# A change to a kernel

A Trainium2 kernel in Tile for eight cores. Each change is traced through the code before it is run; then its result is given, and at the end why.

## The reference

~~~python
import numpy as np
import jax
import jax.numpy as jnp
def _softmax(x, axis=-1):
    return jax.nn.softmax(x, axis=axis)
def _gelu(x):
    return jax.nn.gelu(x, approximate=True)
def _silu(x):
    return jax.nn.silu(x)
def _sigmoid(x):
    return jax.nn.sigmoid(x)
def _layernorm(x, axis=-1, eps=1e-05):
    m = jnp.mean(x, axis=axis, keepdims=True)
    v = jnp.var(x, axis=axis, keepdims=True)
    return (x - m) / jnp.sqrt(v + eps)
def _scatter_add(tgt, idx, src, axis=0):
    return tgt.at[idx].add(src)
def _segment_sum(src, seg, n):
    return jax.ops.segment_sum(src, seg, n)
kernel_name = 'mk_sandwich_d1_jaxref_r8_e9c993'
def setup_float32(seed: int=0):
    np.random.seed(seed)
    _w = jnp.asarray
    def _L0_attn_setup():
        import jax, jax.numpy as jnp
        import numpy as np
        B, T, C = (2, 256, 128)
        LAT = 32
        N_HEAD = 16
        HEAD_DIM = C // N_HEAD
        SCALE = 1.0 / np.sqrt(HEAD_DIM).astype(np.float32)
        key = jax.random.key(0)
        ks = jax.random.split(key, 9)
        s_in = 0.02
        return {'x': jax.random.normal(ks[0], (B, T, C), dtype=jnp.float32), 'wq_lat': jax.random.normal(ks[1], (C, LAT), dtype=jnp.float32) * s_in, 'wk_lat': jax.random.normal(ks[2], (C, LAT), dtype=jnp.float32) * s_in, 'wv_lat': jax.random.normal(ks[3], (C, LAT), dtype=jnp.float32) * s_in, 'wq_heads': jax.random.normal(ks[4], (LAT, C), dtype=jnp.float32) * s_in, 'wk_heads': jax.random.normal(ks[5], (LAT, C), dtype=jnp.float32) * s_in, 'wv_heads': jax.random.normal(ks[6], (LAT, C), dtype=jnp.float32) * s_in, 'w_proj': jax.random.normal(ks[7], (C, C), dtype=jnp.float32) * s_in, 'b_proj': jnp.zeros((C,), dtype=jnp.float32)}
    _L0_attn_in = _L0_attn_setup()
    def _L0_ffn_setup():
        import jax, jax.numpy as jnp
        import numpy as np
        D = 128
        E = 12
        HS = 2 * D
        HR = 3 * D
        TAU = 1.5
        def _geglu(h):
            a, g = jnp.split(h, 2, axis=-1)
            return a * jax.nn.gelu(g, approximate=False)
        key = jax.random.key(0)
        ks = jax.random.split(key, 12)
        def xavier(k, shape):
            fan_in, fan_out = (shape[-2], shape[-1])
            lim = jnp.sqrt(6.0 / (fan_in + fan_out))
            return jax.random.uniform(k, shape, jnp.float32, -lim, lim)
        x = jax.random.normal(ks[0], (2, 128, D), jnp.float32)
        Ws1 = xavier(ks[1], (D, 2 * HS))
        bs1 = jnp.zeros((2 * HS,), jnp.float32)
        Ws2 = xavier(ks[2], (HS, D))
        bs2 = jnp.zeros((D,), jnp.float32)
        We1 = xavier(ks[3], (E, D, 2 * HR))
        be1 = jnp.zeros((E, 2 * HR), jnp.float32)
        We2 = xavier(ks[4], (E, HR, D))
        be2 = jnp.zeros((E, D), jnp.float32)
        Wr = xavier(ks[5], (D, E))
        br = jnp.zeros((E,), jnp.float32)
        return {'x': x, 'Ws1': Ws1, 'bs1': bs1, 'Ws2': Ws2, 'bs2': bs2, 'We1': We1, 'be1': be1, 'We2': We2, 'be2': be2, 'Wr': Wr, 'br': br}
    _L0_ffn_in = _L0_ffn_setup()
    _d = {'L0_attn_x': _L0_attn_in['x'], 'L0_attn_wq_lat': _L0_attn_in['wq_lat'], 'L0_attn_wk_lat': _L0_attn_in['wk_lat'], 'L0_attn_wv_lat': _L0_attn_in['wv_lat'], 'L0_attn_wq_heads': _L0_attn_in['wq_heads'], 'L0_attn_wk_heads': _L0_attn_in['wk_heads'], 'L0_attn_wv_heads': _L0_attn_in['wv_heads'], 'L0_attn_w_proj': _L0_attn_in['w_proj'], 'L0_attn_b_proj': _L0_attn_in['b_proj'], 'L0_ffn_Ws1': _L0_ffn_in['Ws1'], 'L0_ffn_bs1': _L0_ffn_in['bs1'], 'L0_ffn_Ws2': _L0_ffn_in['Ws2'], 'L0_ffn_bs2': _L0_ffn_in['bs2'], 'L0_ffn_We1': _L0_ffn_in['We1'], 'L0_ffn_be1': _L0_ffn_in['be1'], 'L0_ffn_We2': _L0_ffn_in['We2'], 'L0_ffn_be2': _L0_ffn_in['be2'], 'L0_ffn_Wr': _L0_ffn_in['Wr'], 'L0_ffn_br': _L0_ffn_in['br']}
    _x0 = _d['L0_attn_x']
    _d['L0_attn_x'] = jax.random.normal(jax.random.fold_in(jax.random.key(0), 1), (16, 512, 128), dtype=_x0.dtype)
    del _x0
    return _d
def reference_float32(L0_attn_x, L0_attn_wq_lat, L0_attn_wk_lat, L0_attn_wv_lat, L0_attn_wq_heads, L0_attn_wk_heads, L0_attn_wv_heads, L0_attn_w_proj, L0_attn_b_proj, L0_ffn_Ws1, L0_ffn_bs1, L0_ffn_Ws2, L0_ffn_bs2, L0_ffn_We1, L0_ffn_be1, L0_ffn_We2, L0_ffn_be2, L0_ffn_Wr, L0_ffn_br):
    def _L0_attn_ref(x, wq_lat, wk_lat, wv_lat, wq_heads, wk_heads, wv_heads, w_proj, b_proj):
        import jax, jax.numpy as jnp
        import numpy as np
        B, T, C = (2, 256, 128)
        LAT = 32
        N_HEAD = 16
        HEAD_DIM = C // N_HEAD
        SCALE = 1.0 / np.sqrt(HEAD_DIM).astype(np.float32)
        Bx, Tx, Cx = x.shape
        q = x @ wq_lat @ wq_heads
        k = x @ wk_lat @ wk_heads
        v = x @ wv_lat @ wv_heads
        q = q.reshape(Bx, Tx, N_HEAD, HEAD_DIM).transpose(0, 2, 1, 3)
        k = k.reshape(Bx, Tx, N_HEAD, HEAD_DIM).transpose(0, 2, 1, 3)
        v = v.reshape(Bx, Tx, N_HEAD, HEAD_DIM).transpose(0, 2, 1, 3)
        att = jnp.einsum('bhqd,bhkd->bhqk', q, k) * SCALE
        causal = jnp.tril(jnp.ones((Tx, Tx), dtype=bool))
        att = jnp.where(causal[None, None], att, -jnp.inf)
        att = jax.nn.softmax(att, axis=-1)
        y = jnp.einsum('bhqk,bhkd->bhqd', att, v)
        y = y.transpose(0, 2, 1, 3).reshape(Bx, Tx, Cx)
        return y @ w_proj + b_proj
    def _L0_ffn_ref(x, Ws1, bs1, Ws2, bs2, We1, be1, We2, be2, Wr, br):
        import jax, jax.numpy as jnp
        import numpy as np
        D = 128
        E = 12
        HS = 2 * D
        HR = 3 * D
        TAU = 1.5
        def _geglu(h):
            a, g = jnp.split(h, 2, axis=-1)
            return a * jax.nn.gelu(g, approximate=False)
        B, T, Dm = x.shape
        xf = x.reshape(-1, Dm)
        ys = _geglu(xf @ Ws1 + bs1) @ Ws2 + bs2
        logits = (xf @ Wr + br) / TAU
        top_val, top_idx = jax.lax.top_k(logits, 2)
        top_w = jax.nn.softmax(top_val, axis=-1)
        onehot = jax.nn.one_hot(top_idx, E, dtype=x.dtype)
        w = jnp.einsum('nke,nk->ne', onehot, top_w)
        h = jnp.einsum('nd,edh->enh', xf, We1) + be1[:, None, :]
        act = _geglu(h)
        yE = jnp.einsum('enh,ehd->end', act, We2) + be2[:, None, :]
        yr = jnp.einsum('end,ne->nd', yE, w)
        return (ys + yr).reshape(B, T, Dm)
    x = L0_attn_x
    x = x + _layernorm(_L0_attn_ref(_layernorm(x, axis=-1), L0_attn_wq_lat, L0_attn_wk_lat, L0_attn_wv_lat, L0_attn_wq_heads, L0_attn_wk_heads, L0_attn_wv_heads, L0_attn_w_proj, L0_attn_b_proj), axis=-1)
    x = x + _layernorm(_L0_ffn_ref(_layernorm(x, axis=-1), L0_ffn_Ws1, L0_ffn_bs1, L0_ffn_Ws2, L0_ffn_bs2, L0_ffn_We1, L0_ffn_be1, L0_ffn_We2, L0_ffn_be2, L0_ffn_Wr, L0_ffn_br), axis=-1)
    return x
_drawn_inputs = setup_float32
def setup_float32(seed=0):
    import zlib
    import numpy as np
    out = dict(_drawn_inputs(seed))
    spreads = {'L0_attn_b_proj': (0.0, 0.1),
     'L0_ffn_bs1': (0.0, 0.1),
     'L0_ffn_bs2': (0.0, 0.1),
     'L0_ffn_be1': (0.0, 0.1),
     'L0_ffn_be2': (0.0, 0.1),
     'L0_ffn_br': (0.0, 0.1)}
    factors = {'L0_attn_wq_lat': 8.0,
     'L0_attn_wk_lat': 8.0,
     'L0_attn_wv_lat': 4.041,
     'L0_attn_wq_heads': 8.0,
     'L0_attn_wk_heads': 8.0,
     'L0_attn_wv_heads': 3.88,
     'L0_attn_w_proj': 3.796}
    for name, (base, spread) in spreads.items():
        noise = np.random.default_rng([zlib.crc32(name.encode()), seed]).standard_normal(out[name].shape)
        drawn = base * np.exp(spread * noise) if base else spread * noise
        out[name] = jnp.asarray(drawn.astype(out[name].dtype))
    for name, factor in factors.items():
        out[name] = (out[name] * factor).astype(out[name].dtype)
    return out
def setup_inputs():
    return {k: jnp.asarray(v).astype(jnp.bfloat16) for k, v in setup_float32(0).items()}
def reference(**inputs):
    out = reference_float32(**{k: v.astype(jnp.float32) for k, v in inputs.items()})
    return jax.tree.map(lambda v: v.astype(jnp.bfloat16), out)
~~~

## The kernel

This version passes the check below. Parts that the changes do not touch are left out, as marked.

~~~python
# ... lines 1 to 3 stand in the diff
BF = mybir.dt.bfloat16
F16 = mybir.dt.float16
F32 = mybir.dt.float32
U32 = mybir.dt.uint32
I16 = mybir.dt.int16
ACTF = mybir.ActivationFunctionType
ALU = mybir.AluOpType
AX = mybir.AxisListType
LIM = 60.0
RD = 4
NS = 1024
WIN = [min(512, NS // (r + 1)) for r in range(12)]
CAP = [320, 216, 170, 160, 148, 128, 112, 96, 88, 80, 72, 64]
ES = 768 + 384
ET = mybir.EngineType
def input_shard_spec():
    return {"L0_attn_x": (("core_a", "core_b", "hbm"), None, None)}
def kernel(tc, ins, outs):
    nc = tc.nc
    out = outs[0]
    V, G, S, T = nc.vector, nc.gpsimd, nc.scalar, nc.tensor
    SC = 1.0 / (8.0 ** 0.5)
    EPS = 1e-5
    with tc.sbuf_pool(name="const", bufs=1) as cp, tc.sbuf_pool(name="work", bufs=2) as wp, \
            tc.sbuf_pool(name="pp", bufs=5) as ppool, \
            tc.psum_pool(name="ps_m", bufs=2) as ps_m:
        cm_s, cm_y = tc.psum_pool(name="ps_s", bufs=2), tc.psum_pool(name="ps_y", bufs=1)
        ps_s, ps_y = cm_s.__enter__(), cm_y.__enter__()
        S.preload_act_table_set("natural_log_exp_and_others")
        x = cp.tile([128, 8, 128], BF, name="x")
        lat = cp.tile([128, 96], BF, name="lat")
        hd, hdv = cp.tile([64, 128], BF, name="hd"), cp.tile([32, 128], BF, name="hdv")
# ... lines 36 to 51 left out
        wflat = wall[:].rearrange("p e h -> p (e h)")
        wbr = wp.tile([128, 8, 512], BF, name="Pw")[:].rearrange("p a b -> p (a b)")
        wraw, brow = wbr[:, 0:524], wbr[:, 524:1048]
        bra = wp.tile([128, 4, 2, NS], F16, name="Poh", bufs=1)[:].rearrange("p a b c -> p (a b c)").bitcast(BF)
        brs = [bra[:, 2304 * i:2304 * i + 2304] for i in range(3)] + [wp.tile([128, 8, 512], BF, name="Pw")[:].rearrange("p a b -> p (a b)")[:, 0:2304]]
# ... lines 57 to 63 left out
        ws2 = cp.tile([128, 2, 128], BF, name="ws2")
        nc.sync.dma_start(out=ws2[:], in_=ins["L0_ffn_Ws2"][:, :].rearrange("(k p) d -> p k d", p=128))
        b2 = cp.tile([128, 128], BF, name="b2")
        gT = [cp.tile([128, 512], BF, name=f"gT{b}") for b in range(2)]
# ... lines 68 to 70 left out
        identb = cp.tile([128, 128], BF, name="identb")
# ... lines 72 to 74 left out
        mq = cp.tile([128, 8], F32, name="mq")
        epsc = cp.tile([128, 1], F32, name="epsc")
        nhalf = cp.tile([128, 8], F32, name="nhalf")
        onesj = cp.tile([128, 4, 32], BF, name="onesj")
        wpe = cp.tile([128, 128], BF, name="wpe")
        u32 = lambda ap: ap.bitcast(U32)
        vp, xg = [], []
        for b in range(2):
            vp.append(cp.tile([128, 4, 4, 160], BF, name=f"vp{b}"))
            xg.append(cp.tile([128, NS + 512], F16, name=f"xg{b}"))
        man = tc.manual_schedule(engines={ET.PE, ET.Activation, ET.DVE})
        man.__enter__()
        V.memset(onesj[:], 0.0)
        V.memset(wpe[:], 0.0)
        G.memset(ones[:], 1.0)
        G.affine_select(out=identb[:], in_=ones[:], pattern=[[1, 128]], compare_op=ALU.is_equal, fill=0.0, base=0, channel_multiplier=-1)
# ... lines 91 to 95 left out
        V.tensor_copy(out=ident[:], in_=identb[:])
        V.tensor_reduce(out=mq[:], in_=identb[:].rearrange("p (i j d) -> p j i d", i=2, j=8), axis=AX.XY, op=ALU.add)
        def warm(n):
            pm = ps_m.tile([128, 2, 128], F32, name="pm", tag="m")
            for _ in range(n):
                T.matmul(pm[:], lhsT=wpe[:], rhs=wpe[:].unsqueeze(1).broadcast_to([128, 2, 128]), start=True, stop=True)
        iota12 = cp.tile([128, 12], F32, name="iota12")
        iota_s = cp.tile([128, NS], F16, name="iota_s")
        info0 = cp.tile([128, 4], F32, name="info0")
        eoff = cp.tile([128, 12], F32, name="eoff")
        def late_consts():
            G.memset(u32(b2[:]), 0)
            nc.sync.dma_start(out=b2[0:12, :], in_=ins["L0_ffn_be2"][:, :])
            nc.sync.dma_start(out=b2[12:13, :], in_=one(ins["L0_ffn_bs2"][:]))
            G.memset(u32(brow[96:128]), 0)
            G.memset(u32(vp[1][:].rearrange("p a b c -> p (a b c)")), 0)
            G.affine_select(out=tri[:], in_=ones[:], pattern=[[1, 128]], compare_op=ALU.is_gt, fill=0.0, base=0, channel_multiplier=-1)
            G.iota(iota12[:], pattern=[[1, 12]], base=0, channel_multiplier=0, allow_small_or_imprecise_dtypes=True)
            G.iota(iota_s[:], pattern=[[1, NS]], base=0, channel_multiplier=0, allow_small_or_imprecise_dtypes=True)
            G.iota(info0[:], pattern=[[128, 4]], base=0, channel_multiplier=1, allow_small_or_imprecise_dtypes=True)
# ... lines 116 to 121 stand in the diff
                G.memset(u32(gT[b][:]), 0)
                G.memset(u32(xg[b][:, NS:]), 0)
            for i, t_ in enumerate(brs):
                G.memset(u32(t_[96:128]), 0)
                nc.sync.dma_start(out=t_[0:127].rearrange("p (e h) -> p e h", e=3), in_=ins["L0_ffn_We1"][3 * i:3 * i + 3, 127:128, :].rearrange("e p h -> p e h").broadcast_to([127, 3, 768]))
            for k in range(3):
                nc.sync.dma_start(out=wall[:, :, 768 + 128 * k:896 + 128 * k], in_=ins["L0_ffn_We2"][:, 128 * k:128 * k + 128, :].rearrange("e p d -> p e d"))
        def brow_load():
            nc.sync.dma_start(out=brow[0:127, 0:512], in_=ins["L0_ffn_Ws1"][127:128, :].broadcast_to([127, 512]))
            nc.sync.dma_start(out=brow[0:127, 512:524], in_=ins["L0_ffn_Wr"][127:128, :].broadcast_to([127, 12]))
        ws1 = cp.tile([128, 524], F16, name="ws1")
        wall16 = wflat.bitcast(F16).rearrange("p (e h) -> p e h", e=12)
        def fold_weights():
            V.tensor_tensor(out=ws1[:], in0=wraw, in1=brow, op=ALU.subtract)
            yield
            for i in range(4):
                V.tensor_tensor(out=wall16[:, 3 * i:3 * i + 3, 0:768], in0=wall[:, 3 * i:3 * i + 3, 0:768], in1=brs[i].rearrange("p (e h) -> p e h", e=3), op=ALU.subtract)
                yield
        def drain(g):
            for _ in g:
                pass
        def ln_stats(src, n, tag, act=False):
            st = wp.tile([128, n, 6], F32, name="st", tag="st" + tag)
# ... lines 145 to 150 left out
            if act:
                S.activation(out=rs[:], in_=mv[:, :, 1], func=ACTF.Ln, bias=epsc[:])
                S.activation(out=rs[:], in_=rs[:], func=ACTF.Exp, scale=-0.5)
            else:
                V.tensor_scalar(out=rs[:], in0=mv[:, :, 1], scalar1=EPS, scalar2=None, op0=ALU.add)
                G.tensor_tensor(out=rs[:], in0=rs[:], in1=nhalf[:, 0:n], op=ALU.pow)
            return mv, rs
        def normalized(src, mv, rs, xn, t0, n):
            for t in range(n):
                V.tensor_scalar(out=xn[:, t0 + t, :], in0=src(t), scalar1=mv[:, t, 0:1], scalar2=rs[:, t:t + 1], op0=ALU.subtract, op1=ALU.mult)
        mine = cp.tile([128, 8, 128], BF, name="mine")
# ... lines 162 to 166 left out
            pt = ps_m.tile([96, 128], BF, name="pm", tag="m")
# ... lines 168 to 175 left out
        def qkv(b, h, st):
# ... lines 177 to 183 left out
            pT = ps_m.tile([128, 2, 128], F16, name="pm", tag="m")
# ... lines 185 to 194 left out
            pk = ps_m.tile([128, 512], F32, name="pm", tag="m")
            T.matmul(pk[:, 0:256], lhsT=wqkv[:, 128:256], rhs=xT[:], start=True, stop=True)
            pq = ps_m.tile([128, 512], F32, name="pm", tag="m") if first else pk
            q0 = 0 if first else 256
            T.matmul(pq[:, q0:q0 + 256], lhsT=wqkv[:, 0:128], rhs=xT[:], start=True, stop=True)
            qT = wp.tile([128, 512], F16, name="qT", tag="qT")
# ... lines 201 to 205 left out
            pv = ps_m.tile([128, 2, 128], F32, name="pm", tag="m")
# ... lines 207 to 215 left out
        NG, NA = len(GROUPS), 3
# ... lines 217 to 228 left out
        def softexp(b, st, u):
            segs = GROUPS[u // 2]
            P = ppool.tile([128, 2, 512], BF, name="P")
            S.activation(out=P[:], in_=st.pop(("s", u))[:], func=ACTF.Exp, scale=SC)
            kb = segs[0][1]
            v_ = None
            if kb in (1, 3) and len(segs) == 4:
                v_ = P[:].rearrange("p s (a q) -> p s a q", a=4)
                pat = [[0, 2], [0, 4], [1, 128]]
            elif segs[-1][1] == kb:
                v_ = P[:].rearrange("p s (a q) -> p s a q", a=2)[:, :, :, 0:128]
                pat = [[0, 2], [0, 2], [1, 128]]
            if v_ is not None:
                G.affine_select(out=v_, in_=v_, pattern=pat, compare_op=ALU.is_ge, fill=0.0, base=0, channel_multiplier=-1)
            st["p", u] = P
        def pv_mm(b, st, gi, den):
# ... lines 245 to 247 left out
            dst = st["YD", h]
            first = bool(gi in (0, NA) and not den)
            last = bool(gi in (NA - 1, NG - 1) and den)
            Ps = [st["p", 2 * gi], st["p", 2 * gi + 1]]
            for si, (j, kb, co, q0, n) in enumerate(GROUPS[gi]):
                for i in range(4):
                    lh = onesj[:, j, :] if den else vp[b][:, kb, i, 32 * j:32 * j + 32]
                    T.matmul(dst[32 * i:32 * i + 32, den, q0 - 256 * h:q0 - 256 * h + n], lhsT=lh, rhs=Ps[i % 2][:, i // 2, co:co + n],
                             start=(first and si == 0), stop=(last and si == len(GROUPS[gi]) - 1), tile_position=(0, 32 * i), skip_group_check=True)
        def normalize(b, st, h):
            yd = st["YD", h]
            lnd = wp.tile([128, 256], F32, name="lnd", tag="gel", bufs=3)
            rec = wp.tile([128, 256], F32, name="rec")
            S.activation(out=lnd[:], in_=yd[:, 1, :], func=ACTF.Ln)
            S.activation(out=rec[:], in_=lnd[:], func=ACTF.Exp, scale=-1.0)
            if "MT" not in st:
                G.tensor_tensor(out=lnd[:], in0=lnd[:], in1=lnd[:], op=ALU.mult)
                if b + h == 0:
                    G.tensor_scalar(out=okd[:], in0=lnd[:], scalar1=LIM * LIM, scalar2=None, op0=ALU.is_le)
                else:
                    okn = wp.tile([128, 256], BF, name="okn", tag="gel", bufs=3)
                    G.tensor_scalar(out=okn[:], in0=lnd[:], scalar1=LIM * LIM, scalar2=None, op0=ALU.is_le)
                    G.tensor_tensor(out=okd[:], in0=okd[:], in1=okn[:], op=ALU.mult)
# ... lines 271 to 276 stand in the diff
        nslots = cp.tile([1, 2, 13], F32, name="nslots")
        def check_counts(b, regs):
            n = nslots[:, b]
            G.tensor_copy(out=n[:, 0:12], in_=regs[0:1, 1, :])
            d = wp.tile([1, 12], F32, name="dcount")
            G.tensor_tensor(out=d[:], in0=n[:, 1:13], in1=n[:, 0:12], op=ALU.subtract)
            G.tensor_tensor(out=d[:], in0=d[:], in1=caps[:], op=ALU.subtract)
            G.tensor_scalar(out=okc[:, 256 + 12 * b:268 + 12 * b], in0=d[:], scalar1=0.0, scalar2=128.0, op0=ALU.is_le, op1=ALU.mult)
        def unsafe():
            pz = ps_m.tile([1, 256], F32, name="pm", tag="m")
            T.matmul(pz[:], lhsT=ones[:, 0:1], rhs=okd[:], start=True, stop=True)
            V.tensor_copy(out=okc[:, 0:256], in_=pz[:])
            z = wp.tile([1, 2], F32, name="z")
            V.tensor_reduce(out=z[:, 0:1], in_=okc[:], axis=AX.X, op=ALU.min)
            fl = wp.tile([1, 2], I16, name="fl")
            V.tensor_scalar(out=fl[:, 0:1], in0=z[:, 0:1], scalar1=127.5, scalar2=None, op0=ALU.is_lt)
            _, v_ = nc.values_load_multi_w_load_instructions(fl[0:1, 0:1], engines=[ET.PE, ET.Activation, ET.DVE, ET.Pool, ET.SP], min_val=0, max_val=1,
                                                             skip_runtime_bounds_check_because="a comparison")
            return v_[0]
        def row_max(b, st):
            st["MT"] = wp.tile([128, 512], BF, name="MT", tag="qT")
            for qb in range(4):
                M = wp.tile([128, 128], BF, name="M", tag="Rv", bufs=1)
                V.memset(M[:], 0.0)
                for u in range(8):
                    s_ps = ps_s.tile([128, 2, 512], F32, name="s_ps")
                    for s in range(2):
                        hs = slice(64 * s, 64 * s + 64)
                        T.matmul(s_ps[:, s, :], lhsT=st["qm"][hs, u, 128 * qb:128 * qb + 128], rhs=st["kT"][hs, :], start=True, stop=True, tile_position=(64 * s, 0))
                    sc = wp.tile([128, 8, 512], BF, name="Pw")[:, 0:4, :].rearrange("p a b -> p (a b)").bitcast(F32).rearrange("p (s k) -> p s k", s=2)
                    S.copy(out=sc, in_=s_ps[:])
                    G.affine_select(out=sc, in_=sc, pattern=[[0, 2], [-1, 512]], compare_op=ALU.is_ge, fill=-3e38, base=128 * qb, channel_multiplier=1)
                    V.tensor_reduce(out=M[:, 2 * u:2 * u + 2], in_=sc, axis=AX.X, op=ALU.max)
                pt = ps_m.tile([128, 128], BF, name="pm", tag="m")
                T.transpose(pt[:], M[:], identb[:])
                V.tensor_scalar(out=st["MT"][:, 128 * qb:128 * qb + 128], in0=pt[:], scalar1=-1.0, scalar2=None, op0=ALU.mult)
        wproj, bproj = cp.tile([128, 128], F16, name="wproj"), cp.tile([128, 128], F16, name="bproj")
        def center_proj():
            for raw, dst in ((wraw2, wproj), (braw, bproj)):
                m = wp.tile([128, 1], F32, name="cmean", bufs=2)
# ... lines 317 to 319 left out
        def post(b, st, h):
            yT = st["yT", h]
            pa = ps_m.tile([128, 2, 128], F32, name="pm", tag="m")
# ... lines 323 to 325 left out
            if h == 0:
                st["xn2"] = wp.tile([128, 4, 128], F16, name="xn2")
                st["xT2"] = wp.tile([128, 512], F16, name="xT2")
                st["mx"] = wp.tile([128, 4, 8], F32, name="mx")
# ... lines 330 to 340 left out
            xn2, xT2 = st["xn2"], st["xT2"]
# ... lines 342 to 344 left out
            pT = ps_m.tile([128, 2, 128], F16, name="pm", tag="m")
# ... lines 346 to 349 left out
            pl = ps_m.tile([128, 2, 12], F32, name="pm", tag="m")
            for t in range(2):
                c0 = 256 * h + 128 * t
# ... lines 353 to 355 left out
            mx, ix, sel2, sel = st["mx"], st["ix"], st["sel2"], st["sel"]
            for t in range(2):
                V.max(out=mx[:, 2 * h + t, :], in_=lg[:, t, :])
            for t in range(2):
                V.max_index(out=ix[:, 2 * h + t, :], in_max=mx[:, 2 * h + t, :], in_values=lg[:, t, :])
            ixf = wp.tile([128, 2, 2], F32, name="ixf")
            V.tensor_copy(out=ixf[:], in_=ix[:, hs, 0:2].rearrange("p t k -> p k t"))
            V.tensor_tensor(out=sel2[:, :, hs, :], in0=iota12[:].unsqueeze(1).unsqueeze(1).broadcast_to([128, 2, 2, 12]),
                            in1=ixf[:].unsqueeze(3).broadcast_to([128, 2, 2, 12]), op=ALU.is_equal)
            V.tensor_tensor(out=sel[:, hs, :], in0=sel2[:, 0, hs, :], in1=sel2[:, 1, hs, :], op=ALU.add)
        def route(b, st):
            mx, sel2, sel = st["mx"], st["sel2"], st["sel"]
            pc = ps_m.tile([128, 5, 12], F32, name="pm", tag="m")
            for t in range(4):
                T.matmul(pc[:, t + 1:5, :], lhsT=ones[:], rhs=sel[:, t, :].unsqueeze(1).broadcast_to([128, 4 - t, 12]), start=(t == 0), stop=False, skip_group_check=True)
            T.matmul(pc[:, 0:4, :], lhsT=tri[:], rhs=sel[:], start=False, stop=True, skip_group_check=True)
# ... lines 372 to 374 left out
            V.scalar_tensor_tensor(out=key[:], in0=cnt[:, 4, :], scalar=16.0, in1=iota12[:], op0=ALU.mult, op1=ALU.subtract)
# ... lines 376 to 378 left out
            V.tensor_tensor(out=cm[:, 1], in0=cm[:, 0], in1=cnt[:, 4, :].unsqueeze(1).broadcast_to(q12), op=ALU.mult)
            ro = wp.tile([128, 2, 12], F32, name="ro")
            V.tensor_reduce(out=ro[:], in_=cm[:], axis=AX.X, op=ALU.add)
            posE = wp.tile([128, 4, 12], F32, name="posE")
            V.tensor_tensor(out=posE[:], in0=cnt[:, 0:4, :], in1=ro[:, 1, :].unsqueeze(1).broadcast_to([128, 4, 12]), op=ALU.add)
            pp_ = wp.tile([128, 2, 4, 12], F32, name="pp_")
            V.tensor_tensor(out=pp_[:], in0=sel2[:], in1=posE[:].unsqueeze(1).broadcast_to([128, 2, 4, 12]), op=ALU.mult)
            pos = wp.tile([128, 2, 4], F32, name="pos")
            V.tensor_reduce(out=pos[:], in_=pp_[:], axis=AX.X, op=ALU.add)
            st["pos"] = pos
            yield
            R = wp.tile([128, 12, 12], F32, name="R")
            V.tensor_tensor(out=R[:], in0=iota12[:].unsqueeze(2).broadcast_to(q12), in1=ro[:, 0, :].unsqueeze(1).broadcast_to(q12), op=ALU.is_equal)
            Rv = wp.tile([128, 2, 12, 12], F32, name="Rv", bufs=1)
            for k in range(2):
                V.tensor_tensor(out=Rv[:, k], in0=R[:], in1=(ro[:, 1, :] if k else eoff[:]).unsqueeze(1).broadcast_to(q12), op=ALU.mult)
            regs = wp.tile([128, 2, 12], F32, name="regs")
            V.tensor_reduce(out=regs[:], in_=Rv[:], axis=AX.X, op=ALU.add)
            ri = wp.tile([128, 2, 16], I16, name="ri")
            V.tensor_copy(out=ri[:, :, 0:12], in_=regs[:])
            st["ri"] = ri
# ... lines 400 to 411 stand in the diff
            G.memset(gate[:, :, 12:13], 1.0)
            G.tensor_tensor(out=gate[:, :, 0:12], in0=gt2[:, 0], in1=gt2[:, 1], op=ALU.add)
            info = wp.tile([128, 4, 2, 2], F16, name="info")
            for k in range(2):
# ... lines 416 to 427 stand in the diff
                px = ps_m.tile([128, 512], F32, name="pm", tag="m")
# ... lines 429 to 436 stand in the diff
                for t in range(4):
                    for k in range(2):
                        T.matmul(pi[:, blk, :], lhsT=P[:, t, k, 128 * blk:128 * blk + 128], rhs=info[:, t, k, :], start=(t + k == 0), stop=(t == 3 and k == 1))
# ... lines 440 to 471 stand in the diff
            for r in range(RD, 12):
# ... lines 473 to 543 stand in the diff
                G.tensor_tensor(out=nm[:], in0=mv[:, :, 0], in1=rs[:], op=ALU.mult)
                G.tensor_scalar(out=nm[:], in0=nm[:], scalar1=-1.0, scalar2=0.0, op0=ALU.mult, op1=ALU.add)
                for t in range(4):
                    S.activation(out=fin[:, t, :], in_=po[:, t, :], func=ACTF.Identity, scale=rs[:, t:t + 1], bias=nm[:, t:t + 1])
                G.tensor_tensor(out=mine[:, 0:4, :], in0=fin[:], in1=x1[:, 0:4, :], op=ALU.add)
            else:
                for t in range(4):
                    V.tensor_scalar(out=fin[:, t, :], in0=po[:, t, :], scalar1=mv[:, t, 0:1], scalar2=rs[:, t:t + 1], op0=ALU.subtract, op1=ALU.mult)
                V.tensor_tensor(out=mine[:, 4:8, :], in0=fin[:], in1=x1[:, 4:8, :], op=ALU.add)
        st0, st1 = {}, {}
        gens = {"A0": qkv(0, 0, st0), "B0": qkv(0, 1, st0), "A1": qkv(1, 0, st1), "B1": qkv(1, 1, st1),
                "pA0": post(0, st0, 0), "pB0": post(0, st0, 1), "pA1": post(1, st1, 0), "pB1": post(1, st1, 1),
                "r0": route(0, st0), "wv": qkv_weights(2, 3), "r1": route(1, st1), "f": fold_weights(), "d0": dispatch(0, st0)}
        go = lambda *names: [next(gens[n], None) for n in names]
        go("A0")
        warm(11)
        drain(qkv_weights(0, 2))
        go("A0", "A0", "B0", "A0")
        s_mm(0, st0, 0)
        s_mm(0, st0, 1)
        def attn(b, st, s0, nxt=None):
# ... lines 565 to 569 left out
            for u in range(2 * NG):
                hs = hooks.get(s0 + u, ())
                go(*[f for f in hs if isinstance(f, str)])
                softexp(b, st, u)
                for f in hs:
                    if not isinstance(f, str):
                        f()
                ahead(u + 2)
                if u >= 2:
                    pv_mm(b, st, u // 2 - 1, u % 2)
        def last0():
            for den in range(2):
                pv_mm(0, st0, NG - 1, den)
# ... lines 583 to 618 stand in the diff
                with tc.psum_pool(name="ps_s", bufs=2) as ps_s, tc.psum_pool(name="ps_y", bufs=1) as ps_y:
                    row_max(b, st)
                    for u in range(2 * NG):
                        s_mm(b, st, u)
                        softexp(b, st, u)
                        if u % 2:
                            for den in range(2):
                                pv_mm(b, st, u // 2, den)
                    for h in range(2):
                        normalize(b, st, h)
# ... lines 629 to 638 stand in the diff
                cc.remote_dma_broadcast_einops(every[:, b], mine[:, 4 * b:4 * b + 4, :].rearrange("p a c -> p (a c)"), remote_sem=cc.sems[b], repeat="R p f -> S p R f")
            for b in range(2):
                cc.wait_inc(cc.sems[b], 16, acquire=[every[:, b]])
        for b in range(2):
            for h in range(2):
                (nc.sync if h == 0 else nc.scalar).dma_start(out=ofl[b, h], in_=every[:, b, :, 256 * h:256 * h + 256])
~~~

## The check

Each version is built for the chip and then run in the instruction-level simulator with its race detector on. The run must end, and the outputs must be finite and agree with the reference within bounds. A version can fail by a data race, a semaphore race, a deadlock, NaN or inf, wrong values, a read of memory that it has not written, or a refusal by the build. The simulator fills memory that was never written with NaN and refuses most reads of bytes that still belong to an earlier tile. Tile gives a tile its slot at its first write; tiles of one tag take their slots in the order in which the code first writes them, while other ready work may be reordered; a deadlock over slots is found when the kernel is built. The race detector takes semaphore waits and drains, with what follows from them, as order. Queue order serves between TensorE's matmuls and transposes, except in the row-tile case below; on another engine it does not order a compute instruction's write after an earlier compute instruction's read, whatever the distance. It also counts as data races, when nothing orders them, two engines on one PSUM bank and 32-partition quadrant, reads included; two matmuls from different row tiles of one tiling mode into one bank and quadrant; and two Pool instructions in which different Q7 cores both read or both write the same 16 partitions, the cores being counted from each operand's start partition. A wait on an engine's compute instruction covers its earlier compute instructions. Most reads of SBUF or PSUM bytes last written under another tensor's name are refused, padding included.

## Change 1, to the kernel above

~~~diff
--- before.py
+++ after.py
@@ -1,3 +1,4 @@
+import math
 import concourse.bass as bass
 import concourse.tile as tile
 from concourse import mybir
@@ -116,6 +117,8 @@
             G.iota(eoff[:], pattern=[[ES, 12]], base=0, channel_multiplier=0, allow_small_or_imprecise_dtypes=True)
             brow_load()
             G.memset(nslots[:], float(NS))
+            G.memset(ebase[:], math.exp(1 / 1.5))
+            G.memset(mone[:], -1.0)
             for r in range(12):
                 G.memset(caps[:, r:r + 1], float(CAP[r]))
             for b in range(2):
@@ -271,6 +274,7 @@
             yT = wp.tile([128, 256], F16, name="yT")
             V.tensor_tensor(out=yT[:], in0=yd[:, 0, :], in1=rec[:], op=ALU.mult)
             st["yT", h] = yT
+        ebase, mone = cp.tile([128, 4], F32, name="ebase"), cp.tile([128, 4], F32, name="mone")
         okd = cp.tile([128, 256], BF, name="okd")
         okc = cp.tile([1, 280], F32, name="okc")
         caps = cp.tile([1, 12], F32, name="caps")
@@ -400,12 +404,13 @@
             if "MT" not in st:
                 check_counts(b, regs)
             yield
-            dlt = wp.tile([128, 4], F32, name="dlt")
-            V.tensor_tensor(out=dlt[:], in0=mx[:, :, 1], in1=mx[:, :, 0], op=ALU.subtract)
             w2 = wp.tile([128, 2, 4], F32, name="w2")
-            S.activation(out=dlt[:], in_=dlt[:], func=ACTF.Tanh, scale=0.5 / 1.5)
-            G.tensor_scalar(out=w2[:, 0, :], in0=dlt[:], scalar1=-0.5, scalar2=0.5, op0=ALU.mult, op1=ALU.add)
-            G.tensor_scalar(out=w2[:, 1, :], in0=dlt[:], scalar1=0.5, scalar2=0.5, op0=ALU.mult, op1=ALU.add)
+            e_ = wp.tile([128, 4], F32, name="dlt")
+            G.tensor_tensor(out=e_[:], in0=mx[:, :, 1], in1=mx[:, :, 0], op=ALU.subtract)
+            G.tensor_tensor(out=e_[:], in0=ebase[:], in1=e_[:], op=ALU.pow)
+            G.tensor_scalar(out=w2[:, 1, :], in0=e_[:], scalar1=1.0, scalar2=None, op0=ALU.add)
+            G.tensor_tensor(out=w2[:, 0, :], in0=w2[:, 1, :], in1=mone[:], op=ALU.pow)
+            G.tensor_tensor(out=w2[:, 1, :], in0=w2[:, 0, :], in1=e_[:], op=ALU.mult)
             gt2 = wp.tile([128, 2, 4, 12], F32, name="gt2")
             G.tensor_tensor(out=gt2[:], in0=sel2[:], in1=w2[:].unsqueeze(3).broadcast_to([128, 2, 4, 12]), op=ALU.mult)
             gate = wp.tile([128, 4, 13], BF, name="gate")
@@ -416,12 +421,12 @@
                 G.tensor_copy(out=info[:, :, k, 0], in_=info0[:])
                 G.tensor_copy(out=info[:, :, k, 1], in_=w2[:, k, :])
             st["info"], st["gate"] = info, gate
-        def onehots(b, pos):
-            P = wp.tile([128, 4, 2, NS], F16, name="Poh", bufs=1)
+        def onehots(st, h):
+            if h == 0:
+                st["P"] = wp.tile([128, 4, 2, NS], F16, name="Poh", bufs=1)
             for t in range(4):
                 for k in range(2):
-                    V.tensor_scalar(out=P[:, t, k, :], in0=iota_s[:], scalar1=pos[:, k, t:t + 1], scalar2=None, op0=ALU.is_equal)
-            return P
+                    V.tensor_scalar(out=st["P"][:, t, k, 512 * h:512 * h + 512], in0=iota_s[:, 512 * h:512 * h + 512], scalar1=st["pos"][:, k, t:t + 1], scalar2=None, op0=ALU.is_equal)
         def dispatch(b, st):
             P, xn2 = st["P"], st["xn2"]
             for h in range(2):
@@ -429,8 +434,10 @@
                 for t in range(4):
                     for k in range(2):
                         T.matmul(px[:], lhsT=xn2[:, t, :], rhs=P[:, t, k, 512 * h:512 * h + 512], start=(t + k == 0), stop=(t == 3 and k == 1))
-                    yield
-                (V.tensor_copy if h == 0 else S.copy)(out=xg[b][:, 512 * h:512 * h + 512], in_=px[:])
+                    if t < 3:
+                        yield
+                (V.tensor_copy if b == 0 else S.copy)(out=xg[b][:, 512 * h:512 * h + 512], in_=px[:])
+                yield
             info = st["info"]
             pi = ps_m.tile([128, 8, 2], F32, name="pm", tag="m")
             for blk in range(8):
@@ -440,32 +447,12 @@
             sinfo = wp.tile([128, 8, 2], F32, name="sinfo")
             V.tensor_copy(out=sinfo[:], in_=pi[:])
             st["si"] = sinfo
-        def scatter(b, sinfo):
-            Pw = wp.tile([128, 8, 512], BF, name="Pw")
+        def scatter(st):
+            st["Pw"] = wp.tile([128, 8, 512], BF, name="Pw")
             for blk in range(8):
-                V.tensor_scalar(out=Pw[:, blk, :], in0=iota_s[:, 0:512], scalar1=sinfo[:, blk, 0:1], scalar2=sinfo[:, blk, 1:2], op0=ALU.is_equal, op1=ALU.mult)
-            return Pw
-        def geglu(dst, nch, W, wa, wg, rhs, via_act=False):
-            per = max(1, min(nch, 512 // W))
-            for c0 in range(0, nch, per):
-                n = min(per, nch - c0)
-                hg = ps_f.tile([128, 512], F32, name="h", tag="h", bufs=4)
-                ha = ps_f.tile([128, 512], F32, name="h", tag="h", bufs=4)
-                for w_, h_ in ((wg, hg), (wa, ha)):
-                    for c in range(n):
-                        T.matmul(h_[:, W * c:W * c + W], lhsT=w_(c0 + c), rhs=rhs, start=True, stop=True)
-                gel = wp.tile([128, 512], BF, name="gel", bufs=3)
-                S.activation(out=gel[:, 0:n * W], in_=hg[:, 0:n * W], func=ACTF.Gelu)
-                if via_act:
-                    hb = wp.tile([128, 512], BF, name="hb", tag="qT")
-                    S.copy(out=hb[:, 0:n * W], in_=ha[:, 0:n * W])
-                    ha = hb
-                V.tensor_tensor(out=dst[:, c0:c0 + n, 0:W], in0=ha[:, 0:n * W].rearrange("p (c w) -> p c w", c=n),
-                                in1=gel[:, 0:n * W].rearrange("p (c w) -> p c w", c=n), op=ALU.mult)
-        def shared(b, xT2):
-            acts = wp.tile([128, 2, 512], BF, name="acts")
-            geglu(acts, 2, 512, lambda c: ws1[:, 128 * c:128 * c + 128], lambda c: ws1[:, 256 + 128 * c:384 + 128 * c], xT2[:], via_act=(b == 0))
-            return acts
+                V.tensor_scalar(out=st["Pw"][:, blk, :], in0=iota_s[:, 0:512], scalar1=st["si"][:, blk, 0:1], scalar2=st["si"][:, blk, 1:2], op0=ALU.is_equal, op1=ALU.mult)
+                if blk % 2:
+                    yield
         def fetch(b, ri):
             ws = {}
             _, wd = nc.values_load_multi_w_load_instructions(ri[0:1, 0, RD:12], engines=[ET.SP], min_val=0, max_val=11 * ES, skip_runtime_bounds_check_because="argsort of 12 expert counts")
@@ -473,71 +460,96 @@
                 ws[r] = wp.tile([128, ES], BF, name=f"wsort{r}", bufs=1)
                 nc.sync.dma_start(out=ws[r][:], in_=wflat[:, bass.ds(wd[r - RD], ES)])
             return ws
-        def experts(b, st, wsort, acts, cap):
+        def registers(st, rd):
             ri = st["ri"]
-            yg = wp.tile([128, NS + 512], BF, name="yg")
             why = "argsort of 12 expert counts; starts are sums of counts"
-            _, wo = nc.values_load_multi_w_load_instructions(ri[0:1, 0, 0:RD], engines=[ET.PE], min_val=0, max_val=11 * ES, skip_runtime_bounds_check_because=why)
-            _, so = nc.values_load_multi_w_load_instructions(ri[0:1, 1, 0:12], engines=[ET.PE], min_val=0, max_val=NS, skip_runtime_bounds_check_because=why)
-            _, sv = nc.values_load_multi_w_load_instructions(ri[0:1, 1, 0:12], engines=[ET.Activation], min_val=0, max_val=NS, skip_runtime_bounds_check_because=why)
+            _, st["wo"] = nc.values_load_multi_w_load_instructions(ri[0:1, 0, 0:rd], engines=[ET.PE], min_val=0, max_val=11 * ES, skip_runtime_bounds_check_because=why)
+            _, st["so"] = nc.values_load_multi_w_load_instructions(ri[0:1, 1, 0:12], engines=[ET.PE], min_val=0, max_val=NS, skip_runtime_bounds_check_because=why)
+            _, st["sv"] = nc.values_load_multi_w_load_instructions(ri[0:1, 1, 0:12], engines=[ET.Activation], min_val=0, max_val=NS, skip_runtime_bounds_check_because=why)
+        def stream(b, st, ranks, cap, via_act):
             w16 = wflat.bitcast(F16)
-            ups = {}
-            def up(r):
-                act = wp.tile([128, 3, 512], BF, name="act", bufs=3)
-                if r < RD:
-                    w1 = lambda c: w16[:, bass.ds(wo[r] + 128 * c, 128)]
-                    w2_ = lambda c: wflat[:, bass.ds(wo[r] + 768 + 128 * c, 128)]
-                else:
-                    ws_ = wsort[r][:]
-                    w1 = lambda c: ws_.bitcast(F16)[:, 128 * c:128 * c + 128]
-                    w2_ = lambda c: ws_[:, 768 + 128 * c:896 + 128 * c]
-                geglu(act, 3, cap[r], w1, lambda c: w1(3 + c), xg[b][:, bass.ds(so[r], cap[r])], via_act=(b == 0))
-                ups[r] = act, w2_
-            def down(r):
-                act, w2_ = ups.pop(r)
+            todo, downs = [], []
+            def product():
+                dst, c0, n, W, ha, gel, r, last = todo.pop()
+                V.tensor_tensor(out=dst[:, c0:c0 + n, 0:W], in0=ha[:, 0:n * W].rearrange("p (c w) -> p c w", c=n),
+                                in1=gel[:, 0:n * W].rearrange("p (c w) -> p c w", c=n), op=ALU.mult)
+                return [(r, dst)] if last and r >= 0 else []
+            def down(r, act):
                 W = cap[r]
+                w2_ = (lambda c: wflat[:, bass.ds(st["wo"][r] + 768 + 128 * c, 128)]) if r < len(st["wo"]) else (lambda c: st["ws"][r][:, 768 + 128 * c:896 + 128 * c])
                 py = ps_f.tile([128, 512], F32, name="y", tag="y", bufs=2)
                 for c in range(3):
                     T.matmul(py[:, 0:W], lhsT=w2_(c), rhs=act[:, c, 0:W], start=(c == 0), stop=(c == 2))
-                S.copy(out=yg[:, bass.ds(sv[r], W)], in_=py[:, 0:W])
-            cpool = (lambda shape, dt: ps_f.tile(shape, dt, name="y", tag="y", bufs=2)) if b == 0 else (lambda shape, dt: ps_m.tile(shape, dt, name="pm", tag="m"))
-            gate = st["gate"]
+                S.copy(out=st["yg"][:, bass.ds(st["sv"][r], W)], in_=py[:, 0:W])
+                st["down"] = r
+            for r in ranks:
+                if r < 0:
+                    W, nch, rhs = 512, 2, st["xT2"][:]
+                    w1 = lambda c: ws1[:, 128 * c:128 * c + 128]
+                    st["acts"] = dst = wp.tile([128, 2, 512], BF, name="acts")
+                else:
+                    if r == 0:
+                        st["yg"] = wp.tile([128, NS + 512], BF, name="yg")
+                    W, nch, rhs = cap[r], 3, xg[b][:, bass.ds(st["so"][r], cap[r])]
+                    if r < len(st["wo"]):
+                        w1 = lambda c: w16[:, bass.ds(st["wo"][r] + 128 * c, 128)]
+                    else:
+                        w1 = lambda c: st["ws"][r][:].bitcast(F16)[:, 128 * c:128 * c + 128]
+                    dst = wp.tile([128, 3, 512], BF, name="act", bufs=3)
+                per = max(1, min(nch, 512 // W))
+                for c0 in range(0, nch, per):
+                    n = min(per, nch - c0)
+                    hg = ps_f.tile([128, 512], F32, name="h", tag="h", bufs=4)
+                    ha = ps_f.tile([128, 512], F32, name="h", tag="h", bufs=4)
+                    for o, h_ in ((nch, hg), (0, ha)):
+                        for c in range(n):
+                            T.matmul(h_[:, W * c:W * c + W], lhsT=w1(o + c0 + c), rhs=rhs, start=True, stop=True)
+                    gel = wp.tile([128, 512], BF, name="gel", bufs=3)
+                    S.activation(out=gel[:, 0:n * W], in_=hg[:, 0:n * W], func=ACTF.Gelu)
+                    if via_act:
+                        hb = wp.tile([128, 512], BF, name="hb", tag="qT")
+                        S.copy(out=hb[:, 0:n * W], in_=ha[:, 0:n * W])
+                        ha = hb
+                    for d in downs:
+                        down(*d)
+                    downs = product() if todo else []
+                    todo.append((dst, c0, n, W, ha, gel, r, c0 + n == nch))
+                    yield
+            for d in downs:
+                down(*d)
+            for d in product():
+                down(*d)
+        def combine(b, st, cut):
+            gate, Pw = st["gate"], st["Pw"]
+            pg = ps_m.tile([13, 512], BF, name="pm", tag="m")
+            for t in range(4):
+                T.transpose(pg[:, 128 * t:128 * t + 128], gate[:, t, :], identb[:])
+            V.tensor_copy(out=gT[b][0:13, :], in_=pg[:])
+            yield
+            po = st["po"] = ps_m.tile([128, 4, 128], F32, name="pm", tag="m")
+            for t in range(4):
+                ts = slice(128 * t, 128 * t + 128)
+                T.matmul(po[:, t, :], lhsT=gT[b][:, ts], rhs=b2[:], start=(t == 0), stop=False, skip_group_check=True)
+                for c in range(2):
+                    T.matmul(po[:, t, :], lhsT=st["acts"][:, c, ts], rhs=ws2[:, c, :], start=False, stop=False, skip_group_check=True)
+            yield
             ys = wp.tile([128, 8, 128], BF, name="ys")
-            Pw = scatter(b, st["si"])
-            def opened():
-                pg = cpool([13, 512], BF)
-                for t in range(4):
-                    T.transpose(pg[:, 128 * t:128 * t + 128], gate[:, t, :], identb[:])
-                V.tensor_copy(out=gT[b][0:13, :], in_=pg[:])
-                po = cpool([128, 4, 128], F32)
-                for t in range(4):
-                    ts = slice(128 * t, 128 * t + 128)
-                    T.matmul(po[:, t, :], lhsT=gT[b][:, ts], rhs=b2[:], start=(t == 0), stop=False, skip_group_check=True)
-                    for c in range(2):
-                        T.matmul(po[:, t, :], lhsT=acts[:, c, ts], rhs=ws2[:, c, :], start=False, stop=False, skip_group_check=True)
-                return po
-            def slots(po, b0, b1):
-                pt_ = cpool([128, 8, 128], BF)
+            for b0, b1 in ((0, cut), (cut, 8)):
+                if b0 == b1:
+                    continue
+                pt_ = ps_m.tile([128, 8, 128], BF, name="pm", tag="m")
                 for blk in range(b0, b1):
-                    T.transpose(pt_[:, blk, :], yg[:, 128 * blk:128 * blk + 128], identb[:])
+                    T.transpose(pt_[:, blk, :], st["yg"][:, 128 * blk:128 * blk + 128], identb[:])
                 S.copy(out=ys[:, b0:b1, :], in_=pt_[:, b0:b1, :])
+                yield
                 for t in range(4):
                     for blk in range(b0, b1):
                         T.matmul(po[:, t, :], lhsT=Pw[:, blk, 128 * t:128 * t + 128], rhs=ys[:, blk, :], start=False, stop=(t == 3 and blk == 7), skip_group_check=True)
-            po = opened() if b else None
-            up(0)
-            for r in range(12):
-                if r < 11:
-                    up(r + 1)
-                down(r)
-                if b and r == 8:
-                    slots(po, 0, 6)
-            if b:
-                slots(po, 6, 8)
-            else:
-                po = opened()
-                slots(po, 0, 8)
+                yield
+        def finish_(b, st):
+            po = st["po"]
             mv, rs = ln_stats(lambda t: po[:, t, :], 4, "d")
+            yield
             fin = wp.tile([128, 4, 128], F32, name="fin", bufs=1)
             if b == 0:
                 nm = wp.tile([128, 4], F32, name="nm")
@@ -583,36 +595,63 @@
             normalize(0, st0, 1)
             warm(2)
         def hot0():
-            st0["P"] = onehots(0, st0["pos"])
+            onehots(st0, 0)
+            onehots(st0, 1)
         w = lambda: warm(1)
         hooks = {0: ["wv", "B0", late_consts, lambda: warm(4)], 1: ["wv", "B0", lambda: warm(2)], 2: ["A0", "B0", w], 3: [w], 4: ["A1", w], 5: [center_proj, w], 6: ["B0"], 7: ["A1", w],
                  8: ["B1", lambda: normalize(0, st0, 0), lambda: warm(2)], 9: ["A1", w], 10: ["A1"], 11: [w], 12: ["A1", "B1"], 13: ["B1", w], 14: ["B1"], 15: [w], 16: ["B1", "f"], 17: ["f", w],
                  18: ["f", w], 19: ["f", w], 20: ["pA0"], 21: [last0], 22: ["pA0", w], 23: ["pB0"], 24: ["pA0", w], 25: ["pB0", w], 26: ["pA0"], 27: ["pA0", "pB0"],
-                 28: ["pB0", lambda: normalize(1, st1, 0), lambda: warm(2)], 29: ["pB0"], 30: ["r0", w], 31: ["pA1", w], 32: [w], 33: ["pA1", w], 34: [hot0, w], 35: [w], 36: [w], 37: ["pA1", w],
-                 38: ["d0"], 39: ["d0"]}
+                 28: ["pB0", lambda: normalize(1, st1, 0), lambda: warm(2)], 29: ["pB0"], 30: ["r0", w], 31: ["pA1", "r0", w], 32: [w, "r0"], 33: ["pA1", w], 34: [hot0, w], 35: [w], 36: [w], 37: ["pA1", w],
+                 38: ["d0", "d0"], 39: ["d0", "d0"]}
         attn(0, st0, 0, st1)
         attn(1, st1, 2 * NG)
         for den in range(2):
             pv_mm(1, st1, NG - 1, den)
         normalize(1, st1, 1)
-        man.__exit__(None, None, None)
-        tc.no_sync_barrier()
         cm_y.__exit__(None, None, None)
         cm_s.__exit__(None, None, None)
         ofl = out[:, :, :].rearrange("(r b) (h p t) c -> b h p r (t c)", b=2, h=2, t=2)
         with tc.psum_pool(name="ps_f", bufs=1, reuse_waits="tile") as ps_f:
-            for n in ("r0", "d0", "f", "pA1", "pB1"):
-                drain(gens[n])
+            drain(gens["f"])
+            st0["ws"] = fetch(0, st0["ri"])
+            gens["e0"] = stream(0, st0, [-1] + list(range(12)), CAP, True)
+            gens["e1"] = stream(1, st1, [-1] + list(range(12)), CAP, False)
+            go("e0", "d0", "d0")
+            go("pB1")
+            go("d0", "d0")
+            registers(st0, RD)
+            go("pA1", "e0", "pA1")
+            go("d0", "pB1")
+            gens["s0"] = scatter(st0)
+            go("s0", "e0", "e0", "e0")
+            go("pB1")
+            go("s0", "e0", "e0")
+            go("pB1", "e0", "pB1", "e0")
+            go("r1", "e0", "s0", "e0")
+            onehots(st1, 0)
             go("r1")
-            st1["P"] = onehots(1, st1["pos"])
-            drain(gens["r1"])
-            drain(dispatch(1, st1))
-            for b, st in ((0, st0), (1, st1)):
-                acts = shared(b, st["xT2"])
-                ws = fetch(b, st["ri"])
-                experts(b, st, ws, acts, CAP)
-                if b == 0:
-                    bad = unsafe()
+            st1["ws"] = fetch(1, st1["ri"])
+            gens["d1"] = None
+            gens["d1"] = dispatch(1, st1)
+            go("e0", "d1", "d1", "e0", "d1", "d1")
+            onehots(st1, 1)
+            go("r1", "e0", "d1", "d1", "e0", "d1", "d1")
+            registers(st1, RD)
+            drain(gens["e0"])
+            go("s0", "e1", "e1", "d1")
+            gens["s1"], gens["c0"], gens["f0"] = scatter(st1), combine(0, st0, 8), finish_(0, st0)
+            go("e1", "c0", "e1", "c0", "e1", "c0", "e1", "c0", "s1", "e1", "f0", "s1", "e1", "s1", "f0", "e1", "s1")
+            gens["c1"], gens["f1"] = combine(1, st1, 6), finish_(1, st1)
+            go("c1", "e1", "c1")
+            while st1.get("down", -1) < 8:
+                go("e1")
+            go("c1", "e1", "c1")
+            drain(gens["e1"])
+            drain(gens["c1"])
+            drain(gens["f1"])
+            bad = unsafe()
+        man.__exit__(None, None, None)
+        tc.no_sync_barrier()
         with tc.If(bad > 0, preferred_fallthrough_block=False):
             for b in range(2):
                 st = {"qm": (st0, st1)[b]["qm"], "kT": (st0, st1)[b]["kT"]}
@@ -629,10 +668,14 @@
                         drain(post(b, st, h))
                 with tc.psum_pool(name="ps_f", bufs=1) as ps_f:
                     drain(route(b, st))
-                    st["P"] = onehots(b, st["pos"])
+                    onehots(st, 0)
+                    onehots(st, 1)
                     drain(dispatch(b, st))
-                    acts = shared(b, st["xT2"])
-                    experts(b, st, fetch(b, st["ri"]), acts, WIN)
+                    registers(st, 12)
+                    drain(scatter(st))
+                    drain(stream(b, st, [-1] + list(range(12)), WIN, False))
+                    drain(combine(b, st, 8))
+                    drain(finish_(b, st))
         every = cp.tile([128, 2, 8, 512], BF, name="every")
         with tc.collective(replica_groups=[list(range(8))], shared_outs=[every[:]], sems=2) as cc:
             for b in range(2):
~~~

### Trace

1. The diff, hunk by hunk:
- `import math`.
- `late_consts` gains memsets of `ebase` and `mone`, which are `cp` tiles [128,4] F32.
- `route`: the Tanh gate becomes Pool subtract, pow, add, pow, mult on `e_` (name `dlt`) and `w2`.
- `onehots` writes half of `Poh` per call. `dispatch` moves its yields and picks the copy engine by `b`.
- `scatter` becomes a generator. `geglu`, `shared` and `experts` become `registers`, `stream`, `combine` and `finish_`, with PSUM tags `h` (4), `y` (2) and `m` (2, the tiles named `pm`).
- Hooks: `r0` three times, `d0` four times. The expert phase now sits inside `manual_schedule`, and `unsafe()` moves to its end.
- The fallback branch calls the new pieces with `WIN` and `registers(st, 12)`.

2. Gate arithmetic. `ebase` is exp(1/1.5), so `pow` with in1 = m1-m0 gives e = exp((m1-m0)/1.5). Then `w2[:,1]` = 1+e, `w2[:,0]` = (1+e)^-1, and `w2[:,1]` = e/(1+e). That is the two-way softmax with the largest logit first. All operands are SBUF, start at partition 0 and are [128,4] F32, and `ALU.pow` on Pool already serves in `ln_stats`. `late_consts` at hook 0 writes `ebase` and `mone` before `r0`'s third step at hook 32. The tiles are created before any hook runs.

3. Generator counts for batch 0. `route` has two yields: the first next gives `pos`, the second `ri`, the third `info` and `gate`. Hooks 30, 31 and 32 supply the three; `hot0` at 34 needs `pos`. `dispatch` yields four times per half, then does the `pi` part on the ninth next. Hooks 38 and 39 give four (half 0 copied). After attention, `d0,d0` and `d0,d0` give half 1. The ninth is in `go("d0", "pB1")`, and `s0` starts after it, so `st0["si"]` exists.

4. Batch 1. `pA1` gets 3+2 nexts and `pB1` gets 1+1+1+2 = 5, the number that `pA0` and `pB0` get before `r0`. `r1` gets three: `onehots(st1, 0)` follows the first, `fetch(1)` the second, `info` the third. `d1` gets 4, then `onehots(st1, 1)`, then 4, then the ninth after `drain(e0)`. `s1` starts after it. `s0` has four nexts before `c0` and `s1` four before `c1`, so all eight blocks of each `Pw` are written.

5. Does `stream` read anything early? e0's first chunk reads `ws1` and `xT2`; `drain(gens["f"])` stands in front. The second next is rank -1's second chunk. Rank 0 starts at the third next, after `registers(st0, RD)` and both halves of `xg[0]`. For batch 1, `registers(st1, RD)` stands before any `e1` next, and d1's eighth next has filled `xg[1]`. No name is read unset.

6. Does the last fold, i=3, hit `Poh` after `hot0` rewrites that slot? Four `f` hooks (16 to 19) cover `ws1` and i=0..2, which read the `Poh` bytes. The fifth runs in the drain and reads `brs[3]`, a `Pw` tile. `Poh` is free by hook 34, and `Pw` has the first slot (`wbr`) for `s0`.

7. Software pipeline of `stream`. Chunk k emits `hg`, `ha`, Gelu, the copy, the earlier downs, then product k-1. Four `h` slots hold chunks k-1 and k; chunk k+1's matmuls need chunk k-1's slots, whose last reader, product k-1, is already emitted. `hb` (tag `qT`, no `bufs`, so the pool's 2) and `gel` (3) go the same way. `act` (3) holds the rank in `todo`, the one in `downs` and the next. For caps 320, 216, 170 the chunks are 3, 2, 1. Total yields: 2+3+2+10 = 17. At the end, leftover `downs` and the last product are both flushed.

8. `wsort{r}` has one slot, and `fetch(1)` is emitted after 11 of e0's nexts, so ranks 6 to 11 of batch 0 are still to be read. Could this lock? The new first writes are SP DMAs that wait for PE reads of e0. SP is outside the manual engines, and no e0 instruction waits for those DMAs; only e1, later in PE order, does. The chain ends.

9. Register values. At `registers(st1, RD)` e0 has had 15 of 17 nexts, so only ranks 10 and 11 start later. The Trainium skill does not say how many registers an engine has, but overlap is small.

10. `pm`, two slots under fixed PE order. `c0`: `pg` is copied within its step, then `po`, then `pt_`; that is two live. `f0` finishes `po` before `c1` begins. `c1` reuses `pt_`'s slot for the second cut, since the `S.copy` precedes it. `d1` has only its `px` open between other steps, and the third `r1` takes no `pm`.

11. The tight place: `px` of d0's half 1 is open across `go("pB1")`, which takes `pa`. Does `pA1`, three steps in, hold a third? Its yields stand in lines left out. Hook 24 runs `pA0`'s third step and then `w` with `pB0` one step in; `w` needs a slot, so what `pA0` holds after step three and `pB0` after step one is likely at most one together. That does not fully exclude `pA1` holding one. The printed lines show no tile kept across that point; this stays the residual risk.

12. `c1` with cut 6 reads `yg` columns 0 to 767. The loop runs until `down` ≥ 8; nine largest of twelve counts sum to at least 768 of 1024. `down(8)` comes in rank 10's trip, so the loop ends. Later windows start at or above 768.

13. PSUM banks. `ps_f` has 4+2 and `ps_m` 2, eight in all. `po` keeps its own bank between the pieces; its `start` clears only that bank. Product reads one PSUM operand. In `f0`, ScalarE reads `po` after `rs`, which follows VectorE's statistics. The skill's bank-collision rule is thus met.

14. `unsafe()` still follows `okd`'s and `okc`'s writers and precedes the `If`. In the fallback, `registers(st, 12)` makes `r < len(wo)` always true, so `st["ws"]` is not needed.

15. Weighing: no fault appears in the printed lines. The riskiest new accesses are `px` held across `pB1` (a slot deadlock if it failed; hook 24 nearly closes it) and `wsort` refilled before e0 ends (closed by e1 alone needing it). The forecast is a pass, with deadlock as the likeliest alternative.

Verdict before the run: it passes the check (chance of passing: 70 in 100).

### Result

The version passed the check.

## Why change 1 passed

A near version gave wrong values:

~~~text
AssertionError: relative error 2.306356e-01 > 2e-2
assert 0.2306355520995203 < 0.02
~~~

From that version to this one:

~~~diff
--- before.py
+++ after.py
@@ -613,8 +613,8 @@
         ofl = out[:, :, :].rearrange("(r b) (h p t) c -> b h p r (t c)", b=2, h=2, t=2)
         with tc.psum_pool(name="ps_f", bufs=1, reuse_waits="tile") as ps_f:
+            drain(gens["f"])
             st0["ws"] = fetch(0, st0["ri"])
             gens["e0"] = stream(0, st0, [-1] + list(range(12)), CAP, True)
             gens["e1"] = stream(1, st1, [-1] + list(range(12)), CAP, False)
-            drain(gens["f"])
             go("e0", "d0", "d0")
             go("pB1")
~~~

The place that the near version breaks is the copy of sorted expert weights. `fetch` issues `nc.sync.dma_start(out=ws[r][:], in_=wflat[:, bass.ds(wd[r - RD], ES)])` for ranks 4 to 11. `fold_weights` rewrites the same bytes in place: BF16 weights become F16 differences through `wall16`. It takes five steps, and hooks 16 to 19 give four (`ws1`, then i = 0, 1, 2). Experts 9, 10 and 11 are folded only by `drain(gens["f"])`, which stands before `st0["ws"] = fetch(0, st0["ri"])`. So the copy carries folded weights.

The near version puts that drain after the fetch. Tile then keeps the order as written: the DMA reads, the fold writes later. Nothing races and every byte is written. But `stream` reads the copy with `.bitcast(F16)`, so in batch 0 any of experts 9 to 11 ranked 4 or later multiplies by raw BF16 bits taken as F16. That fits the finite error 2.306356e-01. Which experts ranked there is not printed. Batch 1's `fetch` comes after the drain in both versions.

The rule comes from how Tile orders accesses: its dependency tracking preserves written order and cannot supply a fold that is written after its reader.

On a chip. No chip run of this version is shown, and a pass in the simulator leaves that open.

The trace in hindsight. The forecast was right. Step 6 came nearest: it counted that the fifth fold "runs in the drain", but tested it only against `Poh` and `Pw`. Step 5 quoted the drain for `ws1`, which hook 16 had already folded, and never set `fetch` against it, so the deciding order went unchecked.

Step 8, "ranks 6 to 11 of batch 0 are still to be read", is short: after 11 nexts the downs of ranks 4 and 5 are also pending, so ranks 4 to 11. Step 13, "Product reads one PSUM operand", holds for e1; e0 copies `ha` to `hb`, so none. Step 7 likewise misnames product k-1 as the last reader of both `h` slots: `hg` is last read by the Gelu, and in e0 `ha` by `S.copy`; these too are already emitted, so its conclusion stands.

Step 11 rested on left-out lines of `post`; the pass settles its slot doubt, step 8's possible lock and step 9's register count for the build.

To carry over. When staged in-place weight folding is interleaved with other work, count the steps already run and check that every copy of those bytes, DMA copies included, is written after the last fold.
